# A change to a kernel

A Trainium2 kernel in raw Bass. Each change is traced through the code before it is run; then its result is given, and at the end why.

## The reference

~~~python
import numpy as np
import jax
import jax.numpy as jnp
def _softmax(x, axis=-1):
    return jax.nn.softmax(x, axis=axis)
def _gelu(x):
    return jax.nn.gelu(x, approximate=True)
def _silu(x):
    return jax.nn.silu(x)
def _sigmoid(x):
    return jax.nn.sigmoid(x)
def _layernorm(x, axis=-1, eps=1e-05):
    m = jnp.mean(x, axis=axis, keepdims=True)
    v = jnp.var(x, axis=axis, keepdims=True)
    return (x - m) / jnp.sqrt(v + eps)
def _scatter_add(tgt, idx, src, axis=0):
    return tgt.at[idx].add(src)
def _segment_sum(src, seg, n):
    return jax.ops.segment_sum(src, seg, n)
kernel_name = 'mk_adj_resnorm_d1_adj_r2_442dab'
def setup_inputs(seed: int=0):
    np.random.seed(seed)
    _w = jnp.asarray
    def _rec_inputs():
        import jax
        import jax.numpy as jnp
        _gk = jax.random.key(seed)
        x = -9.806e-05 + 1 * jax.random.normal(jax.random.fold_in(_gk, 1), (4096, 128), jnp.float32)
        _a = jax.random.bernoulli(jax.random.fold_in(_gk, 2), 0.000976562, (4096, 4096))
        _a = jnp.logical_or(_a, jnp.swapaxes(_a, -1, -2))
        _a = jnp.logical_or(_a, jnp.eye(4096, dtype=bool))
        adj = _a.astype(jnp.int32)
        return (x, adj)
    x, adj = _rec_inputs()
    def _L0_gnn_setup():
        import jax, jax.numpy as jnp
        import numpy as np
        NEG_INF = -9000000000000000.0
        LEAKY_SLOPE = 0.2
        key = jax.random.key(seed)
        k1, k2, k3, k4 = jax.random.split(key, 4)
        N, dim = (2048, 128)
        hidden = jax.random.normal(k1, (N, dim), dtype=jnp.float32)
        adj = jax.random.randint(k2, (N, N), 0, 5)
        W = jax.random.normal(k3, (4, dim), dtype=jnp.float32) * (1.0 / np.sqrt(dim))
        b = jax.random.normal(k4, (4,), dtype=jnp.float32) * 0.01
        return {'hidden': hidden, 'adj': adj, 'W': W, 'b': b}
    _L0_gnn_all = _L0_gnn_setup()
    _L0_gnn_in = {k: v for k, v in _L0_gnn_all.items() if k in ('W', 'b')}
    del _L0_gnn_all
    return {'x': x, 'adj': adj, 'L0_gnn_W': _L0_gnn_in['W'], 'L0_gnn_b': _L0_gnn_in['b']}
def reference(x, adj, L0_gnn_W, L0_gnn_b):
    import jax
    import jax.numpy as jnp
    def _L0_gnn_ref(hidden, adj, W, b):
        import jax, jax.numpy as jnp
        import numpy as np
        NEG_INF = -9000000000000000.0
        LEAKY_SLOPE = 0.2
        hw = hidden[None, :, :] * W[:, None, :]
        e = jnp.einsum('knd,md->knm', hw, hidden) + b[:, None, None]
        e = jax.nn.leaky_relu(e, negative_slope=LEAKY_SLOPE)
        neg = jnp.asarray(NEG_INF, dtype=e.dtype)
        alpha = jnp.where(adj == 1, e[0], neg)
        alpha = jnp.where(adj == 2, e[1], alpha)
        alpha = jnp.where(adj == 3, e[2], alpha)
        alpha = jnp.where(adj == 4, e[3], alpha)
        alpha = jax.nn.softmax(alpha, axis=-1)
        return alpha @ hidden
    x = _layernorm(x + _L0_gnn_ref(x, adj, L0_gnn_W, L0_gnn_b), axis=-1)
    return x
_drawn_inputs = setup_inputs
def setup_inputs(seed=0):
    import zlib
    import numpy as np
    out = dict(_drawn_inputs(seed))
    spreads = {}
    factors = {'L0_gnn_b': 50.318}
    for name, (base, spread) in spreads.items():
        noise = np.random.default_rng([zlib.crc32(name.encode()), seed]).standard_normal(out[name].shape)
        drawn = base * np.exp(spread * noise) if base else spread * noise
        out[name] = jnp.asarray(drawn.astype(out[name].dtype))
    for name, factor in factors.items():
        out[name] = (out[name] * factor).astype(out[name].dtype)
    return out
~~~

## The kernel

This version passes the check below. Parts that the changes do not touch are left out, as marked.

~~~python
import concourse.bass as bass
from concourse import mybir
from contextlib import ExitStack
P = 128
BANK = 512
SLOPE = 0.2
EPS = 1e-5
NEG = -9000000000000000.0
BIG = 2.0 ** 63
X_SCALE = 16.0
XW_SCALE = 64.0
PROB_SCALE = 4096.0
SCORE_SCALE = X_SCALE * XW_SCALE
PAD = 2.0 ** -20
TINY_SUM = 1e-30
FLAG_SCORE = 1e15
FLAG_PART = 32768.0
UNITS = 8
def graph_attention(nc, x_d, adj_d, w_d, b_d, out_d):
    f32, f16, bf16, i32 = mybir.dt.float32, mybir.dt.float16, mybir.dt.bfloat16, mybir.dt.int32
    ALU, ACT, AX = mybir.AluOpType, mybir.ActivationFunctionType, mybir.AxisListType
    N, D = x_d.shape
    HEADS = w_d.shape[0]
    TILES = N // P
    PAIRS = TILES // 2
    HALF = 2 * BANK
    QUARTERS = N // HALF
    BLOCKS = BANK // P
# ... lines 29 to 33 left out
    with ctx:
        def sb(name, shape, dt):
            return ctx.enter_context(nc.sbuf_tensor(name, shape, dt))
        def ps(name, shape, dt):
            return ctx.enter_context(nc.psum_tensor(name, shape, dt))
        def sem(name):
            return ctx.enter_context(nc.semaphore(name))
        x = sb("x", [P, TILES, D], f32)
        xparts = sb("xparts", [P, TILES, 2 * D], f16)
        xT_hi = sb("xT_hi", [P, N], f16)
        xT_lo = sb("xT_lo", [P, N], f16)
        xwT_hi = sb("xwT_hi", [P, N], f16)
        xwT_lo = sb("xwT_lo", [P, N], f16)
# ... lines 47 to 55 left out
        b_all = sb("b_all", [P, HEADS], f32)
        w_scaled = sb("w_scaled", [P, 1], f32)
        relu_bias = sb("relu_bias", [P, 1], f32)
        chunk_max = sb("chunk_max", [P, 2, QUARTERS], f32)
# ... lines 60 to 66 left out
        scaled_sum = sb("scaled_sum", [P, 2, QUARTERS], f32)
        row_sum = sb("row_sum", [P, 2], f32)
        inv_sum = sb("inv_sum", [P, 2], f32)
        y_hi = sb("y_hi", [P, 2, D], f32)
        y = sb("y", [P, 2, D], f32)
        stats = sb("stats", [P, 2, 6], f32)
        mean_var = sb("mean_var", [P, 2, 2], f32)
        var_eps = sb("var_eps", [P, 2], f32)
        rstd = sb("rstd", [P, 2], f32)
        warm = sb("warm", [P, 1], f32)
        minus_half = sb("minus_half", [P, 1], f32)
        normed = sb("normed", [P, 2, D], f32)
        flag_parts = sb("flag_parts", [P, 2 * QUARTERS + 1], f32)
        flag_scaled = sb("flag_scaled", [P, 2 * QUARTERS + 1], f32)
        flag_row = sb("flag_row", [P, 1], f32)
        flag_max = sb("flag_max", [P, 1], f32)
        flag_word = sb("flag_word", [P, 1], i32)
        score_ps = ps("score_ps", [P, 2, HALF], f32)
        work_ps = ps("work_ps", [P, 4, BANK], f32)
        trans_ps = work_ps[:, 0:3, :]
        mixed_ps = work_ps[:, 3, :]
        x_loaded = [sem(f"x_loaded{c}") for c in range(QUARTERS)]
        w_loaded = sem("w_loaded")
        b_loaded = sem("b_loaded")
        cleared = sem("cleared")
        ident_ready = sem("ident_ready")
        xparts_hi = sem("xparts_hi")
        xparts_ready = sem("xparts_ready")
        xT_ready = sem("xT_ready")
        xT_hi_ready = sem("xT_hi_ready")
        xT_split = sem("xT_split")
        adj_begun = sem("adj_begun")
        bias_ready = sem("bias_ready")
        passed = sem("passed")
        adj_loaded = [sem(f"adj_loaded{s}") for s in range(2)]
        mask_ready = sem("mask_ready")
        mask_last_ready = sem("mask_last_ready")
        scores_ready = sem("scores_ready")
        masked_ready = sem("masked_ready")
        relu_ready = sem("relu_ready")
        leaky_ready = sem("leaky_ready")
        max_kept = sem("max_kept")
        max_part_ready = sem("max_part_ready")
        max_pad_ready = sem("max_pad_ready")
# ... lines 111 to 149 left out
        def back(r, lag):
            return (r - lag) // UNITS, (r - lag) % UNITS
        def exists(tile):
            return not isinstance(tile, int) or 0 <= tile < TILES
        def first(tile, n=1):
            return isinstance(tile, int) and tile < n
        def over_pairs(eng, pair, peeled, drained=2):
            for j in range(peeled):
                pair(j)
            with eng.Fori(peeled, PAIRS) as j:
                pair(j)
            for j in range(PAIRS, PAIRS + drained):
                pair(j)
        def set_up_ps(c):
            return score_ps[:, c, :] if c < 2 else \
                work_ps[:, 2 * c - 4:2 * c - 2, :].rearrange("p a b -> p (a b)")
        def settled(eng):
            eng.sem_inc(passed, 1)
        OWN_MASKS = QUARTERS - 1
        T_LAG = 12
        HI_LAG = T_LAG
        LO_LAG = T_LAG + 1
        MIX_LAG = T_LAG + 2
        EXP_LAG = 10
        @block.sync
        def _(sp):
            n = TILES // QUARTERS
            for c in range(QUARTERS):
                sp.dma_start(x[:, n * c:n * c + n, :], x_rows[:, n * c:n * c + n, :]).then_inc(x_loaded[c], 16)
                if c == 1:
                    sp.dma_start(adj[:, 0, 0:N // 2], adj_tiles[:, 0, 0:N // 2]).then_inc(adj_begun, 16)
            sp.dma_start(adj[:, 0, N // 2:N], adj_tiles[:, 0, N // 2:N]).then_inc(adj_loaded[0], 16)
            sp.dma_start(adj[:, 1, :], adj_tiles[:, 1, :]).then_inc(adj_loaded[1], 16)
            STORE_LAG = 5
            def pair(j):
                for s in range(2):
                    i = 2 * j + s
                    if exists(i) and not first(i, 2):
                        sp.wait_ge(mask_ready, OWN_MASKS * (i - 1))
                        sp.wait_ge(mask_last_ready, i - 1)
                        sp.dma_start(adj[:, s, :], adj_tiles[:, bass.ds(i, 1), :]).then_inc(adj_loaded[s], 16)
                    k = i - STORE_LAG
                    if exists(k):
                        store(k, 1 - s)
            def store(k, s):
                sp.wait_ge(norm_ready, k + 1)
                sp.dma_start(out_tiles[:, bass.ds(k, 1), :], normed[:, s, :]).then_inc(stored[s], 16)
            over_pairs(sp, pair, peeled=3, drained=3)
            for s in range(2):
                sp.wait_ge(stored[s], 16 * PAIRS)
            sp.wait_ge(flag_ready, 1)
            general = sp.value_load(flag_word[0:1, 0:1], min_val=0, max_val=1)
            with sp.If(general > 0):
                with sp.Fori(0, TILES) as t:
                    sp.dma_start(adj[:, 0, :], adj_tiles[:, bass.ds(t, 1), :]).then_inc(g_adj, 16)
                    sp.wait_ge(g_norm, t + 1)
                    sp.dma_start(out_tiles[:, bass.ds(t, 1), :], normed[:, 0, :]).then_inc(g_stored, 16)
                sp.wait_ge(g_stored, 16 * TILES)
            sp.nop()
        @block.gpsimd
        def _(pool):
# ... lines 211 to 213 left out
            nc.gpsimd.affine_select(out=ident[:, :], in_=ident[:, :], compare_op=ALU.not_equal, fill=1.0, base=0,
                                    pattern=[[-1, P]], channel_multiplier=1).then_inc(ident_ready, 1)
            def make_mask(i, s):
                pool.wait_ge(adj_loaded[s], 8 * (i - s) + 16)
                if not first(i, 2):
                    pool.wait_ge(masked_ready, QUARTERS * i - QUARTERS)
                settled(pool)
                nc.gpsimd.tensor_scalar(mask_last[:, s, :], adj[:, s, N - HALF:N], -1.0, BIG,
                                        ALU.add, ALU.mult).then_inc(mask_last_ready, 1)
            def leaky(i, s, c):
                q = QUARTERS * i + c
                part = probs[:, s, HALF * c:HALF * c + HALF]
                pool.wait_ge(relu_ready, q + 1)
                nc.gpsimd.tensor_tensor(part, part, relu[:, c % 2, :], ALU.add).then_inc(leaky_ready, 1)
            def layer_norm(i, s):
                pool.wait_ge(var_ready, i + 1)
# ... lines 230 to 239 left out
                nc.gpsimd.tensor_scalar(normed[:, s, :], y[:, s, :], mean_var[:, s, 0:1], rstd[:, s:s + 1],
                                        ALU.subtract, ALU.mult).then_inc(norm_ready, 1)
            make_mask(0, 0)
            def pair(j):
                for s in range(2):
                    i = 2 * j + s
                    for c in range(QUARTERS):
                        if exists(i):
                            leaky(i, s, c)
                        if exists(i) and c == QUARTERS - 1:
                            nc.gpsimd.tensor_copy(row_max[:, bass.ds(i, 1)],
                                                  chunk_max[:, s, QUARTERS - 1:QUARTERS]).then_inc(max_kept, 1)
                        if c == 1 and exists(i - 3):
                            layer_norm(i - 3, 1 - s)
                        if c == 1 and exists(i + 1):
                            make_mask(i + 1, 1 - s)
# ... lines 256 to 262 left out
            nc.gpsimd.partition_all_reduce(flag_max[:, :], flag_row[:, :], P,
                                           bass.bass_isa.ReduceOp.max).then_inc(flag_step_pool, 1)
            pool.wait_ge(flag_step_pool, 1)
            nc.gpsimd.tensor_scalar(flag_word[:, :], flag_max[:, :], 1.0, None, ALU.is_gt).then_inc(flag_ready, 1)
# ... lines 267 to 269 left out
            with pool.If(general > 0):
                for s in range(2):
                    pool.wait_ge(stored[s], 16 * PAIRS)
                with pool.Fori(0, TILES) as t:
                    pool.wait_ge(g_var, t + 1)
                    settled(pool)
                    nc.gpsimd.tensor_scalar(var_eps[:, 0:1], mean_var[:, 0, 1:2], EPS, None,
                                            ALU.add).then_inc(g_pool, 1)
                    pool.wait_ge(g_pool, 2 * t + 1)
                    nc.gpsimd.tensor_tensor(rstd[:, 0:1], var_eps[:, 0:1], minus_half[:, :],
                                            ALU.pow).then_inc(g_pool, 1)
                    pool.wait_ge(g_pool, 2 * t + 2)
                    settled(pool)
                    nc.gpsimd.tensor_scalar(normed[:, 0, :], y[:, 0, :], mean_var[:, 0, 0:1], rstd[:, 0:1],
                                            ALU.subtract, ALU.mult).then_inc(g_norm, 1)
                    pool.wait_ge(g_stored, 16 * t + 16)
            pool.nop()
        @block.tensor
        def _(pe):
            pe.wait_ge(ident_ready, 1)
            for c in range(QUARTERS):
                pe.wait_ge(x_loaded[c], 16)
                for k in range(HALF // P):
                    last = nc.tensor.transpose(set_up_ps(c)[:, P * k:P * k + P], x[:, HALF // P * c + k, :],
                                               ident[:, :])
                last.then_inc(xT_ready, 1)
            def scores(j, r):
                off, u = back(r, 0)
                i = 2 * j + off
                if not exists(i):
                    return
                c, h = u // 2, u % 2
                if isinstance(j, int) and j == 0 and off == 0 and h == 0:
                    pe.wait_ge(xT_split, c + 1)
                if h == 0 and not (isinstance(i, int) and QUARTERS * i + c < 2):
                    pe.wait_ge(masked_ready, QUARTERS * i + c - 1)
                out = score_ps[:, c % 2, h * BANK:h * BANK + BANK]
                cols = slice(u * BANK, u * BANK + BANK)
                rows = bass.ds(P * i, P)
                nc.tensor.matmul(out, xwT_hi[:, rows], xT_hi[:, cols], start=True, stop=False)
                nc.tensor.matmul(out, xwT_hi[:, rows], xT_lo[:, cols], start=False, stop=False)
                nc.tensor.matmul(out, xwT_lo[:, rows], xT_hi[:, cols], start=False, stop=True)\
                    .then_inc(scores_ready, 1)
            def transposes(j, r):
                off, g = back(r, T_LAG)
                i = 2 * j + off
                if not exists(i):
                    return
                if g % 2 == 0:
                    pe.wait_ge(probs_ready, QUARTERS * i + g // 2 + 1)
                if g >= 3 or not first(i):
                    pe.wait_ge(low_ready, UNITS * i + g - (2 if g >= 3 else 4 if g == 2 else 1))
                for k in range(BLOCKS):
                    m = g * BANK + k * P
                    last = nc.tensor.transpose(trans_ps[:, g % 3, P * k:P * k + P], probs[:, off % 2, m:m + P],
                                               ident[:, :])
                last.then_inc(transposed, 1)
            def mix(j, r):
                off, g = back(r, MIX_LAG)
                i = 2 * j + off
                if not exists(i) or g == 0:
                    return
                if g == 1:
                    if first(i):
                        pe.wait_ge(xparts_ready, QUARTERS)
                    else:
                        pe.wait_ge(y_ready, i)
                    mix_unit(i, 0)
                mix_unit(i, g)
            def mix_unit(i, g):
                pe.wait_ge(low_ready, UNITS * i + g + 1)
                for k in range(BLOCKS):
                    m = g * BLOCKS + k
                    hi = probT_hi[:, g % 4, P * k:P * k + P]
                    lo = probT_lo[:, g % 4, P * k:P * k + P]
                    nc.tensor.matmul(mixed_ps[:, 0:2 * D], hi, xparts[:, m, :], start=(m == 0), stop=False,
                                     skip_group_check=True)
                    last = nc.tensor.matmul(mixed_ps[:, 0:D], lo, xparts[:, m, 0:D], start=False,
                                            stop=(m == TILES - 1), skip_group_check=True)
                last.then_inc(mixed, 1)
            def pair(j):
                for r in range(2 * UNITS):
                    scores(j, r)
                    transposes(j, r)
                    mix(j, r)
            over_pairs(pe, pair, peeled=2)
            pe.wait_ge(flag_ready, 1)
            general = pe.value_load(flag_word[0:1, 0:1], min_val=0, max_val=1)
            with pe.If(general > 0):
                for c in range(QUARTERS):
                    if c >= 2:
                        pe.wait_ge(g_xT, c - 1)
                    for k in range(HALF // P):
                        last = nc.tensor.transpose(score_ps[:, c % 2, P * k:P * k + P],
                                                   x[:, HALF // P * c + k, :], ident[:, :])
                    last.then_inc(g_transposed, 1)
                pe.wait_ge(g_xT, QUARTERS)
                with pe.Fori(0, TILES) as t:
                    pe.wait_ge(g_xw, t + 1)
                    for n in range(HEADS * UNITS):
                        u, k = n // HEADS, n % HEADS
                        if n >= 2:
                            pe.wait_ge(g_read, HEADS * UNITS * t + n - 1)
                        nc.tensor.matmul(score_ps[:, n % 2, 0:BANK], relu[:, 0, P * k:P * k + P],
                                         probs[:, 1, u * BANK:u * BANK + BANK], start=True, stop=True)\
                            .then_inc(g_scores, 1)
                    pe.wait_ge(g_probs, t + 1)
                    for g in range(UNITS):
                        for k in range(BLOCKS):
# ... lines 379 to 381 left out
                        last.then_inc(g_probT, 1)
                        pe.wait_ge(g_copied, UNITS * t + g + 1)
                        for k in range(BLOCKS):
                            m = g * BLOCKS + k
                            last = nc.tensor.matmul(mixed_ps[:, 0:D], relu[:, 1, P * k:P * k + P],
                                                    x[:, m, :], start=(m == 0), stop=(m == TILES - 1))
                        last.then_inc(g_mixed, 1)
            pe.nop()
        @block.scalar
        def _(act):
            act.dma_start(w_col[:, :], w_d.rearrange("k d -> d k"), allow_slow_non_contiguous=True).then_inc(w_loaded, 16)
            act.dma_start(b_all[:, :], b_d.rearrange("(a k) -> a k", a=1).broadcast_to([P, HEADS]))\
                .then_inc(b_loaded, 16)
            act.wait_ge(cleared, 2)
            nc.scalar.activation(warm[:, :], minus_half[:, :], ACT.Exp)
            for c in range(QUARTERS):
                cols = slice(HALF * c, HALF * c + HALF)
                act.wait_ge(xT_ready, c + 1)
                nc.scalar.activation(xT_hi[:, cols], set_up_ps(c), ACT.Copy, scale=X_SCALE).then_inc(xT_hi_ready, 1)
                if c == 0:
                    act.wait_ge(bias_ready, 2)
                nc.scalar.activation(xwT_hi[:, cols], set_up_ps(c), ACT.Copy, scale=w_scaled[:, :])\
                    .then_inc(xT_hi_ready, 1)
            for c in range(QUARTERS):
                rows = slice(TILES // QUARTERS * c, TILES // QUARTERS * (c + 1))
                act.wait_ge(x_loaded[c], 16)
                nc.scalar.activation(xparts[:, rows, 0:D], x[:, rows, :], ACT.Copy, scale=X_SCALE)\
                    .then_inc(xparts_hi, 1)
            def do_relu(j, r):
                off, u = back(r, 3)
                i = 2 * j + off
                if u % 2 or not exists(i):
                    return
                q = QUARTERS * i + u // 2
                c = u // 2
                act.wait_ge(masked_ready, q + 1)
                if not (isinstance(q, int) and q < 2):
                    act.wait_ge(leaky_ready, q - 1)
                nc.scalar.activation(relu[:, c % 2, :], probs[:, off % 2, HALF * c:HALF * c + HALF], ACT.Relu,
                                     bias=relu_bias[:, :], scale=1.0 / SLOPE - 1.0).then_inc(relu_ready, 1)
            def do_exp(j, r):
                off, u = back(r, EXP_LAG)
                i = 2 * j + off
                if u % 2 or not exists(i):
                    return
                s, c = off % 2, u // 2
                if c == 0:
                    act.wait_ge(shift_ready, i + 1)
                    if not first(i, 2):
                        act.wait_ge(sum_ready, i - 1)
                act.wait_ge(leaky_ready, QUARTERS * i + c + 1)
                part = probs[:, s, HALF * c:HALF * c + HALF]
                nc.scalar.activation(part, part, ACT.Exp, bias=shift[:, s:s + 1], scale=SLOPE / SCORE_SCALE,
                                     accum_out=part_sum[:, s, c:c + 1]).then_inc(probs_ready, 1)
            def do_high(j, r):
                off, g = back(r, HI_LAG)
                i = 2 * j + off
                if not exists(i):
                    return
                act.wait_ge(transposed, UNITS * i + g + 1)
                if not (isinstance(i, int) and UNITS * i + g < 4):
                    act.wait_ge(mixed, UNITS * i + g - 3)
                nc.scalar.activation(probT_hi[:, g % 4, :], trans_ps[:, g % 3, :], ACT.Copy,
                                     scale=PROB_SCALE).then_inc(high_ready, 1)
            def pair(j):
                for r in range(2 * UNITS):
                    do_high(j, r)
                    do_relu(j, r)
                    do_exp(j, r)
            over_pairs(act, pair, peeled=2)
            act.wait_ge(flag_ready, 1)
            general = act.value_load(flag_word[0:1, 0:1], min_val=0, max_val=1)
            with act.If(general > 0):
                for c in range(QUARTERS):
                    act.wait_ge(g_transposed, c + 1)
                    nc.scalar.activation(probs[:, 1, HALF * c:HALF * c + HALF], score_ps[:, c % 2, :],
                                         ACT.Copy).then_inc(g_xT, 1)
                with act.Fori(0, TILES) as t:
                    act.wait_ge(g_alpha, t + 1)
                    nc.scalar.activation(probs[:, 0, :], probs[:, 0, :], ACT.Exp, bias=shift[:, 0:1],
                                         accum_out=part_sum[:, 0, 0:1]).then_inc(g_probs, 1)
                    for g in range(UNITS):
                        act.wait_ge(g_probT, UNITS * t + g + 1)
                        if g:
                            act.wait_ge(g_mixed, UNITS * t + g)
                        nc.scalar.activation(relu[:, 1, 0:BANK], trans_ps[:, 0, :], ACT.Copy).then_inc(g_copied, 1)
            act.nop()
        @block.vector
        def _(dve):
            dve.wait_ge(w_loaded, 16)
            nc.vector.tensor_scalar(w_scaled[:, :], w_col[:, 0:1], XW_SCALE, None, ALU.mult).then_inc(bias_ready, 1)
            dve.wait_ge(b_loaded, 16)
            nc.vector.tensor_scalar(relu_bias[:, :], b_all[:, 0:1], (1.0 / SLOPE - 1.0) * SCORE_SCALE, None,
                                    ALU.mult).then_inc(bias_ready, 1)
            dve.wait_ge(bias_ready, 2)
            def split(c):
                cols = slice(HALF * c, HALF * c + HALF)
                dve.wait_ge(xT_hi_ready, 2 * c + 2)
                nc.vector.scalar_tensor_tensor(out=xT_lo[:, cols], in0=set_up_ps(c), scalar=X_SCALE,
                                               in1=xT_hi[:, cols], op0=ALU.mult, op1=ALU.subtract)
                nc.vector.scalar_tensor_tensor(out=xwT_lo[:, cols], in0=set_up_ps(c), scalar=w_scaled[:, :],
                                               in1=xwT_hi[:, cols], op0=ALU.mult, op1=ALU.subtract)\
                    .then_inc(xT_split, 1)
            split(0)
            split(1)
            def do_x_low(c):
                rows = slice(TILES // QUARTERS * c, TILES // QUARTERS * (c + 1))
                dve.wait_ge(xparts_hi, c + 1)
                nc.vector.scalar_tensor_tensor(out=xparts[:, rows, D:2 * D], in0=x[:, rows, :], scalar=X_SCALE,
                                               in1=xparts[:, rows, 0:D], op0=ALU.mult, op1=ALU.subtract)\
                    .then_inc(xparts_ready, 1)
            def do_low(j, r):
                off, g = back(r, LO_LAG)
                i = 2 * j + off
                if not exists(i):
                    return
                dve.wait_ge(high_ready, UNITS * i + g + 1)
                if not (isinstance(i, int) and UNITS * i + g < 4):
                    dve.wait_ge(mixed, UNITS * i + g - 3)
                nc.vector.scalar_tensor_tensor(out=probT_lo[:, g % 4, :], in0=trans_ps[:, g % 3, :], scalar=PROB_SCALE,
                                               in1=probT_hi[:, g % 4, :], op0=ALU.mult, op1=ALU.subtract)\
                    .then_inc(low_ready, 1)
            def do_mask(j, r):
                off, u = back(r, 1)
                i = 2 * j + off
                if u % 2 or not exists(i):
                    return
                c, s = u // 2, off % 2
                if c == OWN_MASKS:
                    return
                if first(i) and c == 0:
                    dve.wait_ge(adj_begun, 16)
# ... lines 514 to 517 left out
                nc.vector.tensor_scalar(mask[:, c % 2, :], adj[:, s, HALF * c:HALF * c + HALF], -1.0, BIG,
                                        ALU.add, ALU.mult).then_inc(mask_ready, 1)
            def do_masked(j, r):
                off, u = back(r, 2)
# ... lines 522 to 543 left out
            def do_max(j, r, step):
                off, u = back(r, (8, 9, 9)[step])
                i = 2 * j + off
                if u or not exists(i):
                    return
                s = off % 2
                m = chunk_max[:, s, QUARTERS - 1:QUARTERS]
                if step == 0:
                    dve.wait_ge(masked_ready, QUARTERS * i + QUARTERS)
                    nc.vector.tensor_scalar(max_part[:, s:s + 1], m, PAD / SCORE_SCALE, None,
                                            ALU.mult).then_inc(max_part_ready, 1)
                    nc.vector.tensor_scalar(max_relu[:, s:s + 1], m, 1.0 / SLOPE - 1.0, relu_bias[:, :],
                                            ALU.mult, ALU.add).then_inc(max_relu_ready, 1)
                    dve.wait_ge(max_part_ready, i + 1)
                    nc.vector.scalar_tensor_tensor(out=max_pad[:, s:s + 1], in0=m, scalar=-PAD / SCORE_SCALE,
                                                   in1=max_part[:, s:s + 1], op0=ALU.mult, op1=ALU.max)\
                        .then_inc(max_pad_ready, 1)
                elif step == 1:
                    dve.wait_ge(max_relu_ready, i + 1)
                    nc.vector.scalar_tensor_tensor(out=max_sum[:, s:s + 1], in0=max_relu[:, s:s + 1], scalar=0.0,
                                                   in1=m, op0=ALU.max, op1=ALU.add).then_inc(max_sum_ready, 1)
                else:
                    dve.wait_ge(max_sum_ready, i + 1)
                    dve.wait_ge(max_pad_ready, i + 1)
                    nc.vector.scalar_tensor_tensor(out=shift[:, s:s + 1], in0=max_sum[:, s:s + 1],
                                                   scalar=-SLOPE / SCORE_SCALE, in1=max_pad[:, s:s + 1],
                                                   op0=ALU.mult, op1=ALU.subtract).then_inc(shift_ready, 1)
            def do_tail(j, r, step):
                off, u = back(r, (18, 19, 22, 22, 23, 24)[step])
                i = 2 * j + off
                if u or not exists(i):
                    return
                s = off % 2
                if step == 0:
                    dve.wait_ge(probs_ready, QUARTERS * i + QUARTERS)
                    nc.vector.tensor_scalar(scaled_sum[:, s, :], part_sum[:, s, :], X_SCALE * PROB_SCALE, TINY_SUM,
                                            ALU.mult, ALU.add, accum_out=row_sum[:, s:s + 1]).then_inc(sum_ready, 1)
                elif step == 1:
                    dve.wait_ge(sum_ready, i + 1)
                    nc.vector.reciprocal(inv_sum[:, s:s + 1], row_sum[:, s:s + 1]).then_inc(inv_ready, 1)
                elif step == 2:
                    dve.wait_ge(inv_ready, i + 1)
                    dve.wait_ge(mixed, UNITS * i + UNITS)
                    nc.vector.scalar_tensor_tensor(out=y_hi[:, s, :], in0=mixed_ps[:, 0:D],
                                                   scalar=inv_sum[:, s:s + 1],
                                                   in1=x[:, bass.ds(i, 1), :].rearrange("p a d -> p (a d)"),
                                                   op0=ALU.mult, op1=ALU.add).then_inc(y_hi_ready, 1)
                elif step == 3:
                    dve.wait_ge(y_hi_ready, i + 1)
                    if not first(i, 2):
                        dve.wait_ge(norm_ready, i - 1)
                    nc.vector.scalar_tensor_tensor(out=y[:, s, :], in0=mixed_ps[:, D:2 * D],
                                                   scalar=inv_sum[:, s:s + 1], in1=y_hi[:, s, :],
                                                   op0=ALU.mult, op1=ALU.add).then_inc(y_ready, 1)
                elif step == 4:
                    dve.wait_ge(y_ready, i + 1)
                    nc.vector.bn_stats(stats[:, s, :], y[:, s, :]).then_inc(stats_ready, 1)
                else:
                    dve.wait_ge(stats_ready, i + 1)
                    settled(dve)
                    nc.vector.bn_aggr(mean_var[:, s, :], stats[:, s, :]).then_inc(var_ready, 1)
            def do_range_flag(n):
                part = (xT_hi, xwT_hi)[n // QUARTERS][:, HALF * (n % QUARTERS):HALF * (n % QUARTERS) + HALF]
                nc.vector.tensor_reduce(flag_parts[:, n:n + 1], part, AX.X, ALU.max,
                                        apply_absolute_value=True).then_inc(flag_step, 1)
            def do_flags():
                n = 2 * QUARTERS
                dve.wait_ge(max_kept, TILES)
                nc.vector.tensor_reduce(flag_parts[:, n:n + 1], row_max[:, :], AX.X, ALU.max,
                                        apply_absolute_value=True).then_inc(flag_step, 1)
                dve.wait_ge(flag_step, n + 1)
                nc.vector.tensor_scalar(flag_scaled[:, 0:n], flag_parts[:, 0:n], 1.0 / FLAG_PART, None,
                                        ALU.mult).then_inc(flag_step, 1)
                nc.vector.tensor_scalar(flag_scaled[:, n:n + 1], flag_parts[:, n:n + 1], 1.0 / FLAG_SCORE, None,
                                        ALU.mult).then_inc(flag_step, 1)
                dve.wait_ge(flag_step, n + 3)
                nc.vector.tensor_reduce(flag_row[:, :], flag_scaled[:, :], AX.X, ALU.max).then_inc(flag_local, 1)
            def pair(j):
                for r in range(2 * UNITS):
                    do_tail(j, r, 2)
                    do_low(j, r)
                    do_tail(j, r, 3)
                    do_tail(j, r, 4)
                    do_tail(j, r, 5)
                    do_max(j, r, 1)
                    do_mask(j, r)
                    do_masked(j, r)
                    do_max(j, r, 2)
                    do_tail(j, r, 0)
                    do_tail(j, r, 1)
                    if isinstance(j, int) and j == 0 and r in (1, 2):
                        split(r + 1)
                    if isinstance(j, int) and j == 0 and r in (5, 7, 9, 11):
                        do_x_low((r - 5) // 2)
                    if isinstance(j, int) and j == 1 and r % 2 == 1:
                        do_range_flag(r // 2)
                    if isinstance(j, int) and j == PAIRS and r == 3:
                        do_flags()
                    do_max(j, r, 0)
            over_pairs(dve, pair, peeled=2)
            dve.wait_ge(flag_ready, 1)
            general = dve.value_load(flag_word[0:1, 0:1], min_val=0, max_val=1)
            with dve.If(general > 0):
                dve.wait_ge(norm_ready, TILES)
                STEPS = HEADS + UNITS * (3 + 3 * HEADS) + 4
                with dve.Fori(0, TILES) as t:
                    done = 0
                    def own(instruction):
                        nonlocal done
                        done += 1
                        instruction.then_inc(g_dve, 1)
                        dve.wait_ge(g_dve, STEPS * t + done)
                    dve.wait_ge(g_xT, QUARTERS)
                    dve.wait_ge(g_adj, 16 * t + 16)
                    for k in range(HEADS):
                        own(nc.vector.tensor_scalar(relu[:, 0, P * k:P * k + P],
                                                    probs[:, 1, bass.ds(P * t, P)],
                                                    w_col[:, k:k + 1], None, ALU.mult))
                    nc.vector.tensor_copy(row_sum[:, 1:2], row_sum[:, 0:1]).then_inc(g_xw, 1)
                    for u in range(UNITS):
# ... lines 664 to 681 left out
                    nc.vector.tensor_scalar(shift[:, 0:1], chunk_max[:, 0, 0:1], -1.0, None,
                                            ALU.mult).then_inc(g_alpha, 1)
                    dve.wait_ge(g_probs, t + 1)
                    own(nc.vector.reciprocal(inv_sum[:, 0:1], part_sum[:, 0, 0:1]))
# ... lines 686 to 694 left out
                    STEPS_USED = done
                assert STEPS_USED == HEADS + UNITS * (3 + 3 * HEADS) + 4, STEPS_USED
            dve.nop()
_INS = ["x", "adj", "L0_gnn_W", "L0_gnn_b"]
def kernel(**inputs):
# ... lines 700 to 705 left out
    for name in _INS:
        a = np.ascontiguousarray(inputs[name])
        arrays[f"in_{name}"] = a
        args.append(nc.dram_tensor(f"in_{name}", a.shape, mb.dt.from_np(a.dtype), kind="ExternalInput").ap())
    out = nc.dram_tensor("out", inputs["x"].shape, mb.dt.float32, kind="ExternalOutput").ap()
# ... lines 711 to 713 left out
~~~

## The check

Each version is built for the chip and then run in the instruction-level simulator with its race detector on. The run must end, and the outputs must be finite and agree with the reference within bounds. A version can fail by a data race, a semaphore race, a deadlock, NaN or inf, wrong values, a read of memory that it has not written, or a refusal by the build. The simulator fills memory that was never written with NaN and refuses most reads of bytes that still belong to an earlier tile. The race detector takes semaphore waits and drains, with what follows from them, as order. Queue order serves between TensorE's matmuls and transposes, except in the row-tile case below; on another engine it does not order a compute instruction's write after an earlier compute instruction's read, whatever the distance. It also counts as data races, when nothing orders them, two engines on one PSUM bank and 32-partition quadrant, reads included; two matmuls from different row tiles of one tiling mode into one bank and quadrant; and two Pool instructions in which different Q7 cores both read or both write the same 16 partitions, the cores being counted from each operand's start partition. A wait on an engine's compute instruction covers its earlier compute instructions. Most reads of SBUF or PSUM bytes last written under another tensor's name are refused, padding included.

## Change 1, to the kernel above

~~~diff
--- before.py
+++ after.py
@@ -76,8 +76,8 @@
         warm = sb("warm", [P, 1], f32)
         minus_half = sb("minus_half", [P, 1], f32)
         normed = sb("normed", [P, 2, D], f32)
-        flag_parts = sb("flag_parts", [P, 2 * QUARTERS + 1], f32)
-        flag_scaled = sb("flag_scaled", [P, 2 * QUARTERS + 1], f32)
+        flag_parts = sb("flag_parts", [P, 2 * PAIRS + 1], f32)
+        flag_scaled = sb("flag_scaled", [P, 2 * PAIRS + 1], f32)
         flag_row = sb("flag_row", [P, 1], f32)
         flag_max = sb("flag_max", [P, 1], f32)
         flag_word = sb("flag_word", [P, 1], i32)
@@ -95,6 +95,10 @@
         xT_ready = sem("xT_ready")
         xT_hi_ready = sem("xT_hi_ready")
         xT_split = sem("xT_split")
+        xwT_hi_begun = sem("xwT_hi_begun")
+        xwT_begun = sem("xwT_begun")
+        xwT_hi_ready = sem("xwT_hi_ready")
+        xwT_split = sem("xwT_split")
         adj_begun = sem("adj_begun")
         bias_ready = sem("bias_ready")
         passed = sem("passed")
@@ -161,8 +165,11 @@
             for j in range(PAIRS, PAIRS + drained):
                 pair(j)
         def set_up_ps(c):
-            return score_ps[:, c, :] if c < 2 else \
-                work_ps[:, 2 * c - 4:2 * c - 2, :].rearrange("p a b -> p (a b)")
+            return work_ps[:, 2 * (c % 2):2 * (c % 2) + 2, :].rearrange("p a b -> p (a b)")
+        def xw_columns(c):
+            return slice(P if c == 0 else HALF * c, HALF * c + HALF)
+        def in_set_up_ps(c):
+            return set_up_ps(c)[:, P if c == 0 else 0:HALF]
         def settled(eng):
             eng.sem_inc(passed, 1)
         OWN_MASKS = QUARTERS - 1
@@ -286,21 +293,30 @@
             pool.nop()
         @block.tensor
         def _(pe):
-            pe.wait_ge(ident_ready, 1)
-            for c in range(QUARTERS):
+            def make_xT(c):
                 pe.wait_ge(x_loaded[c], 16)
+                if c >= 2:
+                    pe.wait_ge(xT_split, c - 1)
+                    pe.wait_ge(xwT_split, c - 1)
                 for k in range(HALF // P):
                     last = nc.tensor.transpose(set_up_ps(c)[:, P * k:P * k + P], x[:, HALF // P * c + k, :],
                                                ident[:, :])
                 last.then_inc(xT_ready, 1)
+            pe.wait_ge(ident_ready, 1)
+            make_xT(0)
+            make_xT(1)
             def scores(j, r):
                 off, u = back(r, 0)
                 i = 2 * j + off
                 if not exists(i):
                     return
                 c, h = u // 2, u % 2
-                if isinstance(j, int) and j == 0 and off == 0 and h == 0:
+                if first(i) and h == 0:
                     pe.wait_ge(xT_split, c + 1)
+                if u == 0 and first(i):
+                    pe.wait_ge(xwT_begun, 1)
+                elif u == 0 and first(i, 2):
+                    pe.wait_ge(xwT_split, 1)
                 if h == 0 and not (isinstance(i, int) and QUARTERS * i + c < 2):
                     pe.wait_ge(masked_ready, QUARTERS * i + c - 1)
                 out = score_ps[:, c % 2, h * BANK:h * BANK + BANK]
@@ -315,6 +331,9 @@
                 i = 2 * j + off
                 if not exists(i):
                     return
+                if g == 0 and first(i):
+                    pe.wait_ge(xT_split, QUARTERS)
+                    pe.wait_ge(xwT_split, QUARTERS)
                 if g % 2 == 0:
                     pe.wait_ge(probs_ready, QUARTERS * i + g // 2 + 1)
                 if g >= 3 or not first(i):
@@ -350,6 +369,8 @@
             def pair(j):
                 for r in range(2 * UNITS):
                     scores(j, r)
+                    if isinstance(j, int) and j == 0 and r in (3, 5):
+                        make_xT(r // 2 + 1)
                     transposes(j, r)
                     mix(j, r)
             over_pairs(pe, pair, peeled=2)
@@ -394,19 +415,27 @@
                 .then_inc(b_loaded, 16)
             act.wait_ge(cleared, 2)
             nc.scalar.activation(warm[:, :], minus_half[:, :], ACT.Exp)
-            for c in range(QUARTERS):
-                cols = slice(HALF * c, HALF * c + HALF)
+            def xT_high(c):
                 act.wait_ge(xT_ready, c + 1)
-                nc.scalar.activation(xT_hi[:, cols], set_up_ps(c), ACT.Copy, scale=X_SCALE).then_inc(xT_hi_ready, 1)
-                if c == 0:
-                    act.wait_ge(bias_ready, 2)
-                nc.scalar.activation(xwT_hi[:, cols], set_up_ps(c), ACT.Copy, scale=w_scaled[:, :])\
-                    .then_inc(xT_hi_ready, 1)
-            for c in range(QUARTERS):
+                nc.scalar.activation(xT_hi[:, HALF * c:HALF * c + HALF], set_up_ps(c), ACT.Copy,
+                                     scale=X_SCALE).then_inc(xT_hi_ready, 1)
+            def xwT_high(c):
+                nc.scalar.activation(xwT_hi[:, xw_columns(c)], in_set_up_ps(c), ACT.Copy,
+                                     scale=w_scaled[:, :]).then_inc(xwT_hi_ready, 1)
+            def x_high(c):
                 rows = slice(TILES // QUARTERS * c, TILES // QUARTERS * (c + 1))
                 act.wait_ge(x_loaded[c], 16)
                 nc.scalar.activation(xparts[:, rows, 0:D], x[:, rows, :], ACT.Copy, scale=X_SCALE)\
                     .then_inc(xparts_hi, 1)
+            xT_high(0)
+            act.wait_ge(bias_ready, 2)
+            nc.scalar.activation(xwT_hi[:, 0:P], set_up_ps(0)[:, 0:P], ACT.Copy, scale=w_scaled[:, :])\
+                .then_inc(xwT_hi_begun, 1)
+            xT_high(1)
+            xwT_high(0)
+            x_high(0)
+            x_high(1)
+            xwT_high(1)
             def do_relu(j, r):
                 off, u = back(r, 3)
                 i = 2 * j + off
@@ -448,6 +477,10 @@
                     do_high(j, r)
                     do_relu(j, r)
                     do_exp(j, r)
+                    if isinstance(j, int) and j == 0 and r in (3, 5):
+                        xT_high(r // 2 + 1)
+                        xwT_high(r // 2 + 1)
+                        x_high(r // 2 + 1)
             over_pairs(act, pair, peeled=2)
             act.wait_ge(flag_ready, 1)
             general = act.value_load(flag_word[0:1, 0:1], min_val=0, max_val=1)
@@ -474,16 +507,35 @@
             nc.vector.tensor_scalar(relu_bias[:, :], b_all[:, 0:1], (1.0 / SLOPE - 1.0) * SCORE_SCALE, None,
                                     ALU.mult).then_inc(bias_ready, 1)
             dve.wait_ge(bias_ready, 2)
-            def split(c):
+            def split_xT(c):
                 cols = slice(HALF * c, HALF * c + HALF)
-                dve.wait_ge(xT_hi_ready, 2 * c + 2)
+                dve.wait_ge(xT_hi_ready, c + 1)
                 nc.vector.scalar_tensor_tensor(out=xT_lo[:, cols], in0=set_up_ps(c), scalar=X_SCALE,
-                                               in1=xT_hi[:, cols], op0=ALU.mult, op1=ALU.subtract)
-                nc.vector.scalar_tensor_tensor(out=xwT_lo[:, cols], in0=set_up_ps(c), scalar=w_scaled[:, :],
-                                               in1=xwT_hi[:, cols], op0=ALU.mult, op1=ALU.subtract)\
+                                               in1=xT_hi[:, cols], op0=ALU.mult, op1=ALU.subtract)\
                     .then_inc(xT_split, 1)
-            split(0)
-            split(1)
+            def split_xwT(c):
+                dve.wait_ge(xwT_hi_ready, c + 1)
+                nc.vector.scalar_tensor_tensor(out=xwT_lo[:, xw_columns(c)], in0=in_set_up_ps(c),
+                                               scalar=w_scaled[:, :], in1=xwT_hi[:, xw_columns(c)],
+                                               op0=ALU.mult, op1=ALU.subtract).then_inc(xwT_split, 1)
+            split_xT(0)
+            dve.wait_ge(xwT_hi_begun, 1)
+            nc.vector.scalar_tensor_tensor(out=xwT_lo[:, 0:P], in0=set_up_ps(0)[:, 0:P], scalar=w_scaled[:, :],
+                                           in1=xwT_hi[:, 0:P], op0=ALU.mult, op1=ALU.subtract)\
+                .then_inc(xwT_begun, 1)
+            def do_set_up(r):
+                if r == 1:
+                    split_xT(1)
+                elif r == 3:
+                    split_xwT(0)
+                elif r == 4:
+                    split_xwT(1)
+                    split_xT(2)
+                elif r == 6:
+                    split_xT(3)
+                    split_xwT(2)
+                elif r == 7:
+                    split_xwT(3)
             def do_x_low(c):
                 rows = slice(TILES // QUARTERS * c, TILES // QUARTERS * (c + 1))
                 dve.wait_ge(xparts_hi, c + 1)
@@ -602,12 +654,13 @@
                     dve.wait_ge(stats_ready, i + 1)
                     settled(dve)
                     nc.vector.bn_aggr(mean_var[:, s, :], stats[:, s, :]).then_inc(var_ready, 1)
-            def do_range_flag(n):
-                part = (xT_hi, xwT_hi)[n // QUARTERS][:, HALF * (n % QUARTERS):HALF * (n % QUARTERS) + HALF]
-                nc.vector.tensor_reduce(flag_parts[:, n:n + 1], part, AX.X, ALU.max,
+            def do_range_flag(j, n):
+                share = N // PAIRS
+                part = (xT_hi, xwT_hi)[n][:, bass.ds(share * j, share)]
+                nc.vector.tensor_reduce(flag_parts[:, bass.ds(2 * j + n, 1)], part, AX.X, ALU.max,
                                         apply_absolute_value=True).then_inc(flag_step, 1)
             def do_flags():
-                n = 2 * QUARTERS
+                n = 2 * PAIRS
                 dve.wait_ge(max_kept, TILES)
                 nc.vector.tensor_reduce(flag_parts[:, n:n + 1], row_max[:, :], AX.X, ALU.max,
                                         apply_absolute_value=True).then_inc(flag_step, 1)
@@ -631,12 +684,12 @@
                     do_max(j, r, 2)
                     do_tail(j, r, 0)
                     do_tail(j, r, 1)
-                    if isinstance(j, int) and j == 0 and r in (1, 2):
-                        split(r + 1)
-                    if isinstance(j, int) and j == 0 and r in (5, 7, 9, 11):
-                        do_x_low((r - 5) // 2)
-                    if isinstance(j, int) and j == 1 and r % 2 == 1:
-                        do_range_flag(r // 2)
+                    if isinstance(j, int) and j == 0:
+                        do_set_up(r)
+                    if isinstance(j, int) and j == 0 and r in (9, 10, 11, 12):
+                        do_x_low(r - 9)
+                    if not (isinstance(j, int) and j >= PAIRS) and r in (13, 15):
+                        do_range_flag(j, (r - 13) // 2)
                     if isinstance(j, int) and j == PAIRS and r == 3:
                         do_flags()
                     do_max(j, r, 0)
~~~

### Trace

1. The diff, in order, with N=4096, TILES=32, PAIRS=16, QUARTERS=4, HALF=1024.
- `flag_parts` and `flag_scaled` grow from 9 to 33 f32 columns.
- Four semaphores are added: `xwT_hi_begun`, `xwT_begun`, `xwT_hi_ready`, `xwT_split`.
- `set_up_ps(c)` now lies in `work_ps` only: banks 0,1 for even c, banks 2,3 for odd c. `xw_columns` and `in_set_up_ps` leave the first 128 columns out of c=0.
- TensorE: `make_xT(0)` and `make_xT(1)` come first; `make_xT(2)` and `make_xT(3)` are issued at r=3 and r=5 of pair 0. `scores` and `transposes` get new waits.
- ScalarE: `xT_high`, a 128-column xwT start, `xwT_high` and `x_high` replace the two set-up loops; c=2,3 come at r=3,5.
- VectorE: `split` becomes `split_xT` and `split_xwT`, and `do_set_up(r)` places them; `do_x_low` moves to r=9..12.
- Range flags take 256 columns per pair at r=13 and r=15.

2. Flag buffers. `flag_parts[:, bass.ds(2 * j + n, 1)]` runs from column 0 (j=0, n=0) to 31 (j=15, n=1); column 32 is the row maximum. `flag_step` gets 32 + 1 = 33, and `dve.wait_ge(flag_step, n + 1)` asks for 33. Two more make 35 = `n + 3`. Every column is written once before the scaling reads 0:32 and 32. The growth is 192 bytes per partition.

3. Range-flag sources. At j=0, r=13 it reads `xT_hi[:, 0:256]`; VectorE has by then waited for `xT_hi_ready` 4 (split_xT(3), r=6). At r=15 `xwT_hi[:, 0:256]` is covered by the waits on `xwT_hi_begun` 1 and `xwT_hi_ready` 4 (r=7). The loop trips, j=2..15, pass the `not (isinstance(j, int) and j >= PAIRS)` test and end at column 4096; j=16,17 skip. This closes.

4. Are the reused banks free when `make_xT(2)` writes banks 0,1? It waits for `xT_split` 1 and `xwT_split` 1. The second comes from split_xwT(0), which itself waited for `xwT_hi_ready` 1, so ScalarE's xT_high(0), its 128-column start and xwT_high(0) are done, and VectorE's earlier reads with them. `make_xT(3)` waits for 2 and 2, which covers banks 2,3 in the same manner. The later `trans_ps` writes wait for `xT_split` 4 and `xwT_split` 4 at g=0. So no TensorE write meets a reader of the set-up data.

5. Deadlock in pair 0? TensorE r=0 needs `xT_split` 1 and `xwT_begun` 1, both from VectorE's prologue, which needs only xT_high(0) and the 128-column start. TensorE r=2 needs `xT_split` 2, from VectorE r=1. make_xT(2) at TensorE r=3 needs `xwT_split` 1, from VectorE r=3, which needs ScalarE's prologue. split_xT(2) at VectorE r=4 needs ScalarE's r=3 part, which needs `masked_ready` 1 and make_xT(2).
make_xT(3) at r=5 comes after scores r=4, whose `xT_split` 3 comes from VectorE r=4, and needs `xwT_split` 2, also r=4. split_xT(3) at r=6 needs ScalarE r=5, whose `do_relu` needs `masked_ready` 2. The bodies of do_mask and do_masked are partly left out; the printed waits form no cycle.

6. Rows used by scores. Tile 0 reads rows 0:128 of `xwT_hi` and `xwT_lo`, covered by `xwT_begun` 1 (VectorE waited for `xwT_hi_begun` first). Tile 1 reads 128:256, covered by `xwT_split` 1. Tile 8 (j=4) reads the c=1 part, long after the `xwT_split` 4 wait at r=12. Columns follow `xT_split` c+1. All inputs are written before they are read.

7. Who reads the set-up banks at the same time? ScalarE issues, in order: `xT_high(0)` on banks 0,1, which increments `xT_hi_ready` to 1; `act.wait_ge(bias_ready, 2)`; then the `xwT_hi[:, 0:P]` activation reading `set_up_ps(0)[:, 0:P]`, which is work_ps bank 0, all 128 partitions.
VectorE issues `bias_ready` increments 1 and 2, waits for them, then `split_xT(0)`, which has `dve.wait_ge(xT_hi_ready, c + 1)`, that is 1, and reads `in0=set_up_ps(0)`, banks 0,1.

8. Does anything order ScalarE's 128-column read with VectorE's split_xT(0)? VectorE's wait for 1 is met by xT_high(0), the instruction before the 128-column read, so VectorE does not wait for that read. ScalarE's only wait between the two is `bias_ready` 2, whose increments precede split_xT(0), so ScalarE does not wait for split_xT(0) either. The next wait, `dve.wait_ge(xwT_hi_begun, 1)`, comes after split_xT(0) has been issued.
The removed line was `dve.wait_ge(xT_hi_ready, 2 * c + 2)`, which held VectorE until both ScalarE reads of chunk c were complete. That hold is gone.

9. Are two reads harmless? The Trainium skill's PSUM page says that any two engines touching one bank and 32-partition quadrant at once raise a collision, ScalarE reading against VectorE reading included, and that the readers can get wrong data. The check counts it likewise, reads included. Both accesses cover every quadrant of bank 0. A 1024-column VectorE pass from PSUM takes about a microsecond, and the ScalarE read follows on its queue, so overlap in time is likely as well as unordered.

10. The pattern recurs. `xwT_high(0)` reads banks 0,1 after `xT_high(1)`, with only `xT_ready` 2 awaited, so it is unordered with split_xT(0) and with VectorE's `in0=set_up_ps(0)[:, 0:P]` pass. `xwT_high(1)` reads banks 2,3 while `split_xT(1)`, released by `xT_hi_ready` 2, reads them too. At ScalarE r=3 and r=5, `xwT_high(2)` and `xwT_high(3)` follow `xT_high` at once and meet split_xT(2) and split_xT(3).

11. Operand forms. `in_set_up_ps(0)` is a 896-column slice of a flattened two-bank view, f32, read by ScalarE and VectorE with a single PSUM input per instruction; the output slice `xw_columns(0)` = 128:1024 has the same length. `do_x_low` at r=9..12 waits for `xparts_hi` 1..4 and finishes before TensorE's `xparts_ready` 4 wait at r=15. Nothing here is refused on the printed lines.

12. Weighing. Flags, bank reuse by TensorE, row coverage and progress all close. What remains is the pair of steps 7 and 8: ScalarE and VectorE both on work_ps bank 0 in the set-up, with no wait in either direction, on every schedule and before the first score matmul. Wrong data from a collision would be a consequence met later. The forecast is a data race by PSUM bank conflict.

Verdict before the run: it fails with a data race (chance of passing: 5 in 100).

### Result

The version failed with a data race.

~~~text
PsumBankConflict: PSUM bank conflict (core 0): DVE READ(work_ps) and the earlier Activation READ(work_ps) both use PSUM bank 4, partitions 0-31, and nothing orders them: the earlier instruction is Activation instruction #5 and engine DVE is only synchronized with Activation instructions through #4.
Prior Instruction I-1815 : ACT Activation wait:S[bias_ready]>=2 out=[dt.float16@xwT_hi_set:[[4096, 128], [1, 128]]] in=[dt.float32@work_ps_set:[[2048, 128], [1, 128]], 0, dt.float32@w_scaled_set:[[1, 128], [1, 1]], 0] func=ActivationFunctionType.Copy  update:S[xwT_hi_begun]++1
Current Instruction I-2294 : DVE TensorScalarPtr wait:S[xT_hi_ready]>=1 out=[dt.float16@xT_lo_set:[[4096, 128], [1, 1024]]] in=[dt.float32@work_ps_set:[[2048, 128], [1, 1024]], 16, dt.float16@xT_hi_set:[[4096, 128], [1, 1024]]] op0=AluOpType.mult reverse0=False op1=AluOpType.subtract reverse1=False apply_transpose=False is_tensor_scalar_addr=False is_scalar_tensor_tensor=True is_tensor_tensor_scan=False negate_second_output=False  update:S[xT_split]++1
~~~

## Trying a fix

Steps 7, 8 and 10 found it: Activation #5, updating `xwT_hi_begun`, is the 128-column read; DVE's `xT_hi_ready>=1` reaches only #4. Repair needs order on every shared set-up bank; waits for `xwT_hi_begun`, `xwT_begun` and `xwT_hi_ready` supply it, keeping the early start.

~~~diff
--- before.py
+++ after.py
@@ -433,4 +433,5 @@
                 .then_inc(xwT_hi_begun, 1)
             xT_high(1)
+            act.wait_ge(xwT_begun, 1)
             xwT_high(0)
             x_high(0)
@@ -511,4 +512,6 @@
                 cols = slice(HALF * c, HALF * c + HALF)
                 dve.wait_ge(xT_hi_ready, c + 1)
+                if c:
+                    dve.wait_ge(xwT_hi_ready, c + 1)
                 nc.vector.scalar_tensor_tensor(out=xT_lo[:, cols], in0=set_up_ps(c), scalar=X_SCALE,
                                                in1=xT_hi[:, cols], op0=ALU.mult, op1=ALU.subtract)\
@@ -519,6 +522,6 @@
                                                scalar=w_scaled[:, :], in1=xwT_hi[:, xw_columns(c)],
                                                op0=ALU.mult, op1=ALU.subtract).then_inc(xwT_split, 1)
+            dve.wait_ge(xwT_hi_begun, 1)
             split_xT(0)
-            dve.wait_ge(xwT_hi_begun, 1)
             nc.vector.scalar_tensor_tensor(out=xwT_lo[:, 0:P], in0=set_up_ps(0)[:, 0:P], scalar=w_scaled[:, :],
                                            in1=xwT_hi[:, 0:P], op0=ALU.mult, op1=ALU.subtract)\
~~~

Chunk 0 alternates: two ScalarE reads, two VectorE reads, `xwT_high(0)`, `split_xwT(0)`. For chunks 1 to 3 both ScalarE reads precede either VectorE read. Reuse by TensorE still waits for both split counts. The added risk is deadlock, but `xwT_begun` comes from VectorE's prologue, and ScalarE's parts at r=3 and r=5 need only masks and transposes issued earlier. The left-out body of `do_masked` and a fault hidden behind the first remain the main doubts. Chance of passing: 85 in 100.

The patched version passed the check.

The run bears the patch out, though not each hunk alone; the patched version was not run on a chip. It cures the fault with real order, and gives up the overlap of `split_xT(1)` to `split_xT(3)` with the matching `xwT_high(c)`. For chunks 1 to 3, a wait for `xT_split` c + 1 before `xwT_high(c)` was another place, not tried here; for chunk 0 it would leave out VectorE's 128-column pass, which `xwT_begun` covers. "need only masks and transposes issued earlier" is false: `make_xT` also waits for splits, and `x_high` for `x_loaded[c]`.

## Why change 1 failed

The deciding rule is in the check, and the Trainium skill's PSUM page agrees: two engines on one bank and quadrant collide, ScalarE read against VectorE read included. Before the change, `dve.wait_ge(xT_hi_ready, 2 * c + 2)` held each chunk's first VectorE read until both ScalarE reads were complete. A chip is exposed too whenever the two overlap (not run).

The trace in hindsight. Steps 7 and 8 decided it, and the message confirms their pair. Step 10's further pairs are not named by the message; the code leaves them unordered, and the patched version orders them with the `xwT_begun` and `xwT_hi_ready` waits. Step 5's "needs only" is false of VectorE's prologue, which also waits for the loads behind `w_loaded` and `b_loaded`; these depend on no engine's later work, so they add no cycle. Step 5 rested partly on left-out lines of `do_mask` and `do_masked`; the failing run stopped at the conflict and settles nothing about a hang there, while the patched version ran to its end.

To carry over. When a change splits one semaphore that counted two reads of a PSUM bank by another engine, check that the consumer's new wait still covers the last of those reads, or that each read it no longer covers waits for the consumer, since ScalarE and VectorE reads of one bank and quadrant also collide.
